# GNN edge pipeline: one source tile in every second two-group step is built on TensorE from an SBUF-resident three-part table; PSUM and SBUF buffers rearranged to make room

A Trainium2 kernel in Tile, reviewed for correctness before it was run.

## The reference

~~~python
import numpy as np
import jax
import jax.numpy as jnp
def _softmax(x, axis=-1):
    return jax.nn.softmax(x, axis=axis)
def _gelu(x):
    return jax.nn.gelu(x, approximate=True)
def _silu(x):
    return jax.nn.silu(x)
def _sigmoid(x):
    return jax.nn.sigmoid(x)
def _layernorm(x, axis=-1, eps=1e-05):
    m = jnp.mean(x, axis=axis, keepdims=True)
    v = jnp.var(x, axis=axis, keepdims=True)
    return (x - m) / jnp.sqrt(v + eps)
def _scatter_add(tgt, idx, src, axis=0):
    return tgt.at[idx].add(src)
def _segment_sum(src, seg, n):
    return jax.ops.segment_sum(src, seg, n)
kernel_name = 'mk_gnn_resnorm_d1_gnn_r8_220b8f'
def setup_inputs(seed: int=0):
    np.random.seed(seed)
    _w = jnp.asarray
    def _rec_inputs():
        import jax
        import jax.numpy as jnp
        _gk = jax.random.key(seed)
        x = -0.0005121 + 1.001 * jax.random.normal(jax.random.fold_in(_gk, 1), (6250, 64), jnp.float32)
        _s = jax.random.randint(jax.random.fold_in(_gk, 2), (100000,), 0, 6250, jnp.int32)
        _d = jax.random.randint(jax.random.fold_in(_gk, 3), (100000,), 0, 6250, jnp.int32)
        _loop = jnp.arange(6250, dtype=jnp.int32)
        src = jnp.concatenate([_s, _d, _loop])
        dst = jnp.concatenate([_d, _s, _loop])
        _o = jnp.argsort(dst, stable=True)
        src = src[_o]
        dst = dst[_o]
        edge_attr_64 = -8.16379e-05 + 0.999858 * jax.random.normal(jax.random.fold_in(_gk, 11), (206250, 64), jnp.float32)
        return (x, src, dst, edge_attr_64)
    x, src, dst, edge_attr_64 = _rec_inputs()
    def _L0_gnn_setup():
        import jax, jax.numpy as jnp
        import numpy as np
        N = 6250
        EG = 200000
        IN = 64
        OUT = 64
        H = 4
        D = OUT // H
        key = jax.random.key(seed)
        ks = jax.random.split(key, 12)
        s = 1.0 / np.sqrt(IN)
        return {'x': jax.random.normal(ks[0], (N, IN), jnp.float32), 'edge_attr': jax.random.normal(ks[1], (EG, IN), jnp.float32), 'edge_index': jax.random.randint(ks[2], (2, EG), 0, N, jnp.int32), 'Wq': jax.random.uniform(ks[3], (OUT, IN), jnp.float32, -s, s), 'bq': jax.random.uniform(ks[4], (OUT,), jnp.float32, -s, s), 'Wk': jax.random.uniform(ks[5], (OUT, IN), jnp.float32, -s, s), 'bk': jax.random.uniform(ks[6], (OUT,), jnp.float32, -s, s), 'We': jax.random.uniform(ks[7], (OUT, IN), jnp.float32, -s, s), 'be': jax.random.uniform(ks[8], (OUT,), jnp.float32, -s, s), 'Wv': jax.random.uniform(ks[9], (OUT, IN), jnp.float32, -s, s), 'bv': jax.random.uniform(ks[10], (OUT,), jnp.float32, -s, s)}
    _L0_gnn_all = _L0_gnn_setup()
    _L0_gnn_in = {k: v for k, v in _L0_gnn_all.items() if k in ('Wq', 'bq', 'Wk', 'bk', 'We', 'be', 'Wv', 'bv')}
    del _L0_gnn_all
    return {'x': x, 'src': src, 'dst': dst, 'edge_attr_64': edge_attr_64, 'L0_gnn_Wq': _L0_gnn_in['Wq'], 'L0_gnn_bq': _L0_gnn_in['bq'], 'L0_gnn_Wk': _L0_gnn_in['Wk'], 'L0_gnn_bk': _L0_gnn_in['bk'], 'L0_gnn_We': _L0_gnn_in['We'], 'L0_gnn_be': _L0_gnn_in['be'], 'L0_gnn_Wv': _L0_gnn_in['Wv'], 'L0_gnn_bv': _L0_gnn_in['bv']}
def reference(x, src, dst, edge_attr_64, L0_gnn_Wq, L0_gnn_bq, L0_gnn_Wk, L0_gnn_bk, L0_gnn_We, L0_gnn_be, L0_gnn_Wv, L0_gnn_bv):
    import jax
    import jax.numpy as jnp
    def _L0_gnn_ref(x, edge_attr, edge_index, Wq, bq, Wk, bk, We, be, Wv, bv):
        import jax, jax.numpy as jnp
        import numpy as np
        N = 6250
        EG = 200000
        IN = 64
        OUT = 64
        H = 4
        D = OUT // H
        n = x.shape[0]
        Qh = (x @ Wq.T + bq).reshape(n, H, D)
        Kh = (x @ Wk.T + bk).reshape(n, H, D)
        Vh = (x @ Wv.T + bv).reshape(n, H, D)
        Ee = (edge_attr @ We.T + be).reshape(-1, H, D)
        src = edge_index[0]
        dst = edge_index[1]
        score = (Kh[src] * Qh[dst] * (1.0 / np.sqrt(D)) * Ee).sum(-1)
        score = jnp.exp(jnp.clip(score, -5.0, 5.0))
        msg = Vh[src] * score[..., None]
        wV = jax.ops.segment_sum(msg, dst, num_segments=n)
        return wV.reshape(n, H * D)
    edge_index = jnp.stack([src, dst])
    x = _layernorm(x + _L0_gnn_ref(x, edge_attr_64, edge_index, L0_gnn_Wq, L0_gnn_bq, L0_gnn_Wk, L0_gnn_bk, L0_gnn_We, L0_gnn_be, L0_gnn_Wv, L0_gnn_bv), axis=-1)
    return x
_drawn_inputs = setup_inputs
def setup_inputs(seed=0):
    import zlib
    import numpy as np
    out = dict(_drawn_inputs(seed))
    spreads = {}
    factors = {'L0_gnn_bq': 2.919}
    for name, (base, spread) in spreads.items():
        noise = np.random.default_rng([zlib.crc32(name.encode()), seed]).standard_normal(out[name].shape)
        drawn = base * np.exp(spread * noise) if base else spread * noise
        out[name] = jnp.asarray(drawn.astype(out[name].dtype))
    for name, factor in factors.items():
        out[name] = (out[name] * factor).astype(out[name].dtype)
    return out
~~~

## The kernel before

This version passed the check below.

~~~python
from contextlib import ExitStack
import concourse.bass as bass
import concourse.tile as tile
from concourse import mybir
from concourse._compat import with_exitstack
F32 = mybir.dt.float32
BF16 = mybir.dt.bfloat16
I32 = mybir.dt.int32
AF = mybir.ActivationFunctionType
OP = mybir.AluOpType
AX = mybir.AxisListType
P = 128
N = 6250
C = 64
H = 4
D = C // H
E = 206250
T = -(-E // P)
G = 8
NG = -(-T // G)
STEPS = [(g, 2) for g in range(0, NG - 8, 2)] + [(g, 1) for g in range(NG - 8, NG)]
NS = len(STEPS)
NR2 = 112
LG = 4
RG = 16
NB = 50
NR = P * NB
RING = 8
STEP = 31
SLACK = 27
BATCHES = 16, 32, 47
KEYS = 26 * 8
W = 42
CB = 10
KVB = 5
XG = 4
PAD = N
SPARE = N + 1
TABLES = 4
BIG = N // P
REST = N - BIG * P
def tiles_of(g):
    return min(G, T - g * G)
def tiles_in(s):
    return sum(tiles_of(g) for g in groups_of(s))
def groups_of(s):
    return range(STEPS[s][0], STEPS[s][0] + STEPS[s][1])
def about_where(g):
    return STEP * g + g // 32
def layer_norm(nc, pool, acc, p, b):
    mean = pool.tile([P, b], F32, name="mean")[:p]
    nc.vector.tensor_reduce(mean, acc, axis=AX.X, op=OP.add)
    nc.vector.tensor_scalar(mean, mean, 1.0 / C, None, op0=OP.mult)
    nc.vector.tensor_sub(acc, acc, mean[:, :, None].to_broadcast([p, b, C]))
    sq = pool.tile([P, b, C], F32, name="sq")[:p]
    nc.scalar.activation(sq, acc, AF.Square)
    var = pool.tile([P, b], F32, name="var")[:p]
    nc.vector.tensor_reduce(var, sq, axis=AX.X, op=OP.add)
    nc.vector.tensor_scalar(var, var, 1.0 / C, 1e-5, op0=OP.mult, op1=OP.add)
    nc.scalar.activation(var, var, AF.Sqrt)
    nc.vector.reciprocal(var, var)
    nc.vector.tensor_mul(acc, acc, var[:, :, None].to_broadcast([p, b, C]))
@with_exitstack
def tile_gnn(ctx: ExitStack, tc: tile.TileContext, x, xT, wT, bias, beT, weT, eT, src, dst, dst_rows,
             out):
    nc = tc.nc
    consts = ctx.enter_context(tc.tile_pool(name="consts", bufs=1))
    dram = ctx.enter_context(tc.tile_pool(name="dram", bufs=1, space=bass.MemoryType.DRAM))
    ctx.enter_context(tc.manual_schedule())
    kv_tab = dram.tile([NR, 2 * C], F32, name="kv_tab")
    q3_tab = dram.tile([NR, 3 * C], BF16, name="q3_tab")
    kv_v = kv_tab.rearrange("(p b) c -> p b c", p=P)
    q3_v = q3_tab.rearrange("(p b) (i c) -> p b i c", p=P, i=3)
    src_i = consts.tile([P, T], I32, name="src_i")
    dst_i = consts.tile([P, T], I32, name="dst_i")
    kvs = [consts.tile([P, 2 * G, 2 * C], F32, name=f"kv{i}") for i in range(KVB)]
    def kv_of(g):
        s = max(s for s in range(NS) if STEPS[s][0] <= g)
        j = (g - STEPS[s][0]) * G
        return kvs[s % KVB][:, j:j + G, :]
    diff = consts.tile([P, P], I32, name="diff")
    nc.gpsimd.iota(diff, pattern=[[1, P]], base=0, channel_multiplier=-1)
    col_i = consts.tile([P, P], I32, name="col_i")
    nc.gpsimd.iota(col_i, pattern=[[1, P]], base=0, channel_multiplier=0)
    row_i = consts.tile([P, 1], I32, name="row_i")
    nc.gpsimd.iota(row_i, pattern=[[0, 1]], base=0, channel_multiplier=1)
    ident = consts.tile([P, P], F32, name="ident")
    ident_b = consts.tile([P, P], BF16, name="ident_b")
    row = consts.tile([P, 1], F32, name="row")
    row3 = consts.tile([P, 1], F32, name="row3")
    ones_b = consts.tile([3, P], BF16, name="ones_b")
    key = consts.tile([P, T], BF16, name="key")
    key_i = consts.tile([P, KEYS], I32, name="key_i")
    base = consts.tile([2, NR2], I32, name="base")
    above = consts.tile([P, 7, 32], F32, name="above")
    below = consts.tile([P, 7, 32], F32, name="below")
    key_rows = consts.tile([NR2, 2, G * P], BF16, name="key_rows")
    n_wide = consts.tile([1, 1], I32, name="n_wide")
    we_sb = consts.tile([P, 2 * C], F32, name="we_sb")
    be_p = consts.tile([3, G, C], BF16, name="be_p")
    acc = consts.tile([P, RING, 4, C], F32, name="acc")
    loads = ctx.enter_context(tc.tile_pool(name="loads", bufs=4))
    windows = ctx.enter_context(tc.tile_pool(name="windows", bufs=6))
    ET, QW, at = {}, {}, {}
    def fetch_edges(q):
        lo, hi = q * LG * G // 2, min((q + 1) * LG * G, T) // 2
        et = loads.tile([P, LG * G // 2, P], F32, name="et")
        nc.sync.dma_start(et[:, :hi - lo, :], eT[:, lo:hi, :])
        for g in range(q * LG, min((q + 1) * LG, NG)):
            ET[g] = et[:, (g % LG) * G // 2:(g % LG + 1) * G // 2, :]
    def fetch_queries(g):
        if g % RG == 0:
            for i in range(2):
                _, vs = nc.values_load_multi_w_load_instructions(
                    base[i:i + 1, g // 2:(g + RG) // 2], engines=[mybir.EngineType.SP], min_val=0,
                    max_val=N, skip_runtime_bounds_check_because="the least of some destinations")
                for k, v in enumerate(vs):
                    at[g + 2 * k + i] = v
        QW[g] = windows.tile([3 * W, C], BF16, name="qw")
        nc.sync.dma_start(QW[g], q3_tab[bass.ds(at[g], W), :].rearrange("n (i c) -> (n i) c", i=3))
    with tc.tile_pool(name="nodes", bufs=1) as nodes, \
            tc.tile_pool(name="chunks", bufs=3) as chunks, \
            tc.tile_pool(name="npsum", bufs=4, space=bass.MemoryType.PSUM) as npsum:
        nc.vector.memset(acc, 0.0)
        about_i = nodes.tile([NG // 2, 2], I32, name="about_i")
        nc.gpsimd.iota(about_i, pattern=[[STEP, 2]], base=0, channel_multiplier=2 * STEP)
        from_i = nodes.tile([P, 7, 32], I32, name="from_i")
        nc.gpsimd.iota(from_i, pattern=[[32 * STEP + 1, 7], [STEP, 32]], base=P - SLACK,
                       channel_multiplier=0)
        over_i = nodes.tile([P, 6], I32, name="over_i")
        nc.gpsimd.iota(over_i, pattern=[[-16, 6]], base=-16, channel_multiplier=1)
        three_i = nodes.tile([P, W], I32, name="three_i")
        nc.gpsimd.iota(three_i, pattern=[[-3, W]], base=-3, channel_multiplier=1)
        src_x = nodes.tile([P, XG * G], I32, name="src_x")
        nc.scalar.dma_start(src_x, src[:, :XG * G])
        w_sb = nodes.tile([C + 1, 3 * C], F32, name="w_sb")
        nc.sync.dma_start(w_sb[:C, :], wT)
        nc.sync.dma_start(w_sb[C:C + 1, :], bias)
        xT_sb = nodes.tile([C + 1, NR], F32, name="xT_sb")
        rows_i = nodes.tile([NR2, 2, G * P], I32, name="rows_i")
        for i in range(NB // CB):
            s = slice(i * CB * P, (i + 1) * CB * P)
            (nc.scalar, nc.sync)[i % 2].dma_start(xT_sb[:C, s], xT[:, s])
            nc.vector.memset(xT_sb[C:C + 1, s], 1.0)
            if i == 0:
                nc.vector.tensor_scalar(w_sb[:, :C], w_sb[:, :C], 1.0 / D ** 0.5, None, op0=OP.mult)
        wkv = nodes.tile([P, 2, 2 * C], F32, name="wkv")
        nc.vector.memset(wkv, 0.0)
        for i in range(2):
            nc.sync.dma_start(wkv[i * C:(i + 1) * C, i, :], wT[:, :2 * C])
        bkv = nodes.tile([3, 2 * C], F32, name="bkv")
        nc.sync.dma_start(bkv, bias[:, :2 * C].to_broadcast([3, 2 * C]))
        be_sb = nodes.tile([3, C], F32, name="be_sb")
        nc.sync.dma_start(be_sb, beT.to_broadcast([3, C]))
        nc.vector.memset(we_sb, 0.0)
        nc.sync.dma_start(we_sb[:C, :C], weT)
        nc.sync.dma_start(we_sb[C:, C:], weT)
        XS = [nodes.tile([P, G, C], F32, name=f"xs{g}") for g in range(XG)]
        for g in range(XG):
            for j in range(G):
                nc.gpsimd.indirect_dma_start(
                    out=XS[g][:, j, :], out_offset=None, in_=x[:, :],
                    in_offset=bass.IndirectOffsetOnAxis(ap=src_x[:, g * G + j:g * G + j + 1], axis=0))
        nc.vector.tensor_scalar(ident, diff, 0.0, None, op0=OP.is_equal)
        nc.vector.tensor_copy(ident_b, ident)
        nc.vector.tensor_copy(row, row_i)
        about = nodes.tile([NG // 2, 2], F32, name="about")
        nc.vector.tensor_copy(about, about_i)
        over = nodes.tile([P, 6], F32, name="over")
        nc.vector.tensor_scalar(over, over_i, -0.5, None, op0=OP.is_gt)
        more32 = nodes.tile([P, 1], F32, name="more32")
        nc.vector.tensor_reduce(more32, over, axis=AX.X, op=OP.add)
        nc.vector.tensor_scalar(about, about, more32[:NG // 2], None, op0=OP.add)
        three = nodes.tile([P, W], F32, name="three")
        nc.vector.tensor_scalar(three, three_i, -0.5, None, op0=OP.is_gt)
        nc.vector.tensor_reduce(row3, three, axis=AX.X, op=OP.add)
        nc.vector.tensor_scalar(row3, row3, 3.0, None, op0=OP.mult)
        nc.vector.memset(ones_b, 1.0)
        bkv_p = nodes.tile([3, G // 2, 2 * C], BF16, name="bkv_p")
        def three_parts(out_, values, n, times):
            part = nodes.tile([3, n], BF16, name="part", bufs=2)
            mask = nodes.tile([3, 1], F32, name="mask", bufs=2)
            cut = nodes.tile([3, n], F32, name="cut", bufs=2)
            nc.vector.memset(cut, 0.0)
            for i in range(3):
                nc.vector.tensor_copy(part, values)
                nc.vector.tensor_scalar(mask, row[:3], float(i), None, op0=OP.is_equal)
                nc.vector.scalar_tensor_tensor(cut, part, mask, cut, op0=OP.mult, op1=OP.add)
                if i < 2:
                    nc.vector.tensor_sub(values, values, part)
            nc.vector.tensor_copy(out_, cut[:, None, :].to_broadcast([3, times, n]))
        def weights():
            nc.vector.tensor_scalar(wkv[:, :, :C], wkv[:, :, :C], 1.0 / D ** 0.5, None, op0=OP.mult)
            nc.vector.tensor_scalar(bkv[:, :C], bkv[:, :C], 1.0 / D ** 0.5, None, op0=OP.mult)
            three_parts(bkv_p, bkv, 2 * C, G // 2)
        most = nodes.tile([NR2, 2], F32, name="most")
        least = nodes.tile([NR2, 2], F32, name="least")
        def destinations():
            turned = npsum.tile([2, NR2], F32, name="ps")
            nc.tensor.transpose(turned, least, ident[:NR2, :NR2])
            nc.vector.tensor_copy(base, turned)
            nc.vector.tensor_sub(most, most, least)
            nc.vector.tensor_scalar(most, most, W - 0.5, None, op0=OP.is_gt)
            off = nodes.tile([NG // 2, 2], F32, name="off")
            nc.vector.tensor_sub(about, least[:NG // 2], about)
            nc.vector.tensor_scalar(off, about, SLACK + 0.5, None, op0=OP.is_gt)
            nc.vector.tensor_add(most[:NG // 2], most[:NG // 2], off)
            nc.vector.tensor_scalar(off, about, -SLACK - 0.5, None, op0=OP.is_lt)
            nc.vector.tensor_add(most[:NG // 2], most[:NG // 2], off)
            wide = nodes.tile([NR2, 1], F32, name="wide")
            nc.vector.tensor_reduce(wide, most, axis=AX.X, op=OP.add)
            one = nodes.tile([NR2, 1], F32, name="one")
            nc.vector.memset(one, 1.0)
            for i in range(2):
                nc.vector.tensor_scalar(key_rows[:, i], rows_i[:, i], least[:, i:i + 1], 3.0,
                                        op0=OP.subtract, op1=OP.mult)
            return wide, one
        def masks():
            nc.vector.tensor_scalar(from_i, from_i, P - 1, None, op0=OP.bitwise_and)
            from_f = nodes.tile([P, 7, 32], F32, name="from_f")
            nc.vector.tensor_copy(from_f, from_i)
            nc.vector.tensor_scalar(above, from_f, row, None, op0=OP.is_le)
            nc.vector.tensor_scalar(below, from_f, row, None, op0=OP.is_gt)
        q3 = nodes.tile([P, NB, 3, C], BF16, name="q3")
        for i in range(NB // CB):
            bs = slice(i * CB, (i + 1) * CB)
            kv_sb = chunks.tile([P, CB, 2 * C], F32, name="kv_sb")
            for b in range(0, CB, 2):
                ps = npsum.tile([P, 2, 2 * C], F32, name="ps")
                for u in range(2):
                    c0 = (i * CB + b + u) * P
                    nc.tensor.matmul(ps[:, u, :], xT_sb[:, c0:c0 + P], w_sb[:, :2 * C], start=True,
                                     stop=True)
                nc.scalar.activation(kv_sb[:, b:b + 2, :], ps, AF.Copy)
            nc.sync.dma_start(kv_v[:, bs, :], kv_sb)
            if i == 0:
                nc.sync.dma_start(rows_i, dst_rows)
        nc.sync.dma_start(src_i, src)
        nc.sync.dma_start(dst_i, dst)
        for b in range(RING):
            nc.sync.dma_start(acc[:, b, 3, :], x[b * P:(b + 1) * P, :])
        for q in range(2):
            fetch_edges(q)
        weights()
        nc.vector.tensor_reduce(most, rows_i, axis=AX.X, op=OP.max)
        nc.vector.tensor_reduce(least, rows_i, axis=AX.X, op=OP.min)
        wide, one = destinations()
        late = []
        def rest_of_q():
            q, two = late.pop(0)
            nc.scalar.activation(q3[:, two, 1], q, AF.Copy)
            nc.vector.tensor_sub(q3[:, two, 2], q, q3[:, two, 1])
        for i in range(NB // CB):
            for b in range(0, CB, 2):
                two = slice(i * CB + b, i * CB + b + 2)
                ps = npsum.tile([P, 2, 2 * C], F32, name="ps")
                q = ps[:, :, :C]
                for u in range(2):
                    c0 = (i * CB + b + u) * P
                    nc.tensor.matmul(q[:, u, :], xT_sb[:, c0:c0 + P], w_sb[:, 2 * C:], start=True,
                                     stop=True)
                nc.scalar.activation(q3[:, two, 0], q, AF.Copy)
                nc.vector.tensor_sub(q, q, q3[:, two, 0])
                late.append((q, two))
                if len(late) > 1:
                    rest_of_q()
            if late and b == CB - 2:
                rest_of_q()
            bs = slice(i * CB, (i + 1) * CB)
            nc.sync.dma_start(q3_v[:, bs], q3[:, bs])
        three_parts(be_p, be_sb, C, G)
        masks()
        pw = npsum.tile([1, 1], F32, name="ps")
        nc.tensor.matmul(pw, wide, one, start=True, stop=True)
        nc.vector.tensor_copy(n_wide, pw)
        for g in range(4):
            fetch_queries(g)
        for g in range(XG):
            for h in range(2):
                tp = npsum.tile([P, 2, P], F32, name="tp", bufs=2)
                for u in range(2):
                    j = 4 * h + 2 * u
                    nc.tensor.transpose(tp[:, u, :],
                                        XS[g][:, j:j + 2, :].rearrange("p j c -> p (j c)"), ident)
                xe = nodes.tile([P, 2, P], F32, name="xe", bufs=2)
                nc.scalar.activation(xe, tp, AF.Copy)
                pv = npsum.tile([P, 4, 2 * C], F32, name="pv", bufs=2)
                nc.tensor.matmul(pv, ones_b, bkv_p, start=True, stop=False, skip_group_check=True)
                for u in range(2):
                    nc.tensor.matmul(pv[:, 2 * u:2 * u + 2, :], xe[:, u, :], wkv, start=False,
                                     stop=u == 1, skip_group_check=True)
                nc.scalar.activation(kv_of(g)[:, 4 * h:4 * h + 4, :], pv, AF.Copy)
    def edge_values(pe, et, n):
        nc.tensor.matmul(pe[:, :n, :], ones_b, be_p[:, :n, :], start=True, stop=False,
                         skip_group_check=True)
        for u in range(n // 2):
            nc.tensor.matmul(pe[:, 2 * u:2 * u + 2, :], et[:, u, :], we_sb, start=False,
                             stop=u == n // 2 - 1, skip_group_check=True)
    def keys(t0):
        n = min(KEYS, T - t0)
        nc.vector.tensor_scalar(key_i[:, :n], dst_i[:, t0:t0 + n], P - 1, None, op0=OP.bitwise_and)
        nc.vector.tensor_copy(key[:, t0:t0 + n], key_i[:, :n])
    def gather_kv(g, j):
        t = g * G + j
        nc.gpsimd.indirect_dma_start(
            out=kv_of(g)[:, j, :], out_offset=None, in_=kv_tab[:, :],
            in_offset=bass.IndirectOffsetOnAxis(ap=src_i[:, t:t + 1], axis=0))
    for g in range(XG, 2 * KVB - 2):
        for j in range(G):
            gather_kv(g, j)
    rv = nc.values_load(n_wide[0:1, 0:1], min_val=0, max_val=NR2 * 4)
    with tc.If(rv == 0) as branch:
        with tc.tile_pool(name="work", bufs=2) as work, \
                tc.tile_pool(name="accp", bufs=1) as accp, \
                tc.tile_pool(name="fixed", bufs=1, space=bass.MemoryType.PSUM) as fixed, \
                tc.tile_pool(name="psum", bufs=1, space=bass.MemoryType.PSUM) as psum:
            TO, OH, PE, PQ, M3, PA = ({} for _ in range(6))
            small = fixed.tile([P, P + 2 * G * H], F32, name="small")
            col, score_all = small[:, :P], small[:, P:]
            nc.vector.tensor_copy(col, col_i)
            def gather(s):
                for g in groups_of(s):
                    for j in range(tiles_of(g)):
                        gather_kv(g, j)
            def spread(g):
                pb = psum.tile([P, G, P], F32, name="pb")
                for b in range(0, tiles_of(g), 4):
                    nc.tensor.matmul(pb[:, b:b + 4, :],
                                     ident_b[:NR2, g // 2:g // 2 + 1].to_broadcast([NR2, P]),
                                     key_rows[:, g % 2, b * P:(b + 4) * P], start=True, stop=True)
                return pb
            def edges(s, k):
                g = STEPS[s][0] + k
                if k == 0:
                    PE[s] = psum.tile([P, 2 * G, C], F32, name="pe")
                edge_values(PE[s][:, k * G:(k + 1) * G], ET[g], tiles_of(g))
            def onehot_rows(g, pb):
                n = tiles_of(g)
                TO[g] = work.tile([3 * W, G, P], BF16, name="to", bufs=3)
                nc.vector.tensor_scalar(TO[g][:, :n, :], pb[:3 * W, :n, :], row3[:3 * W], None,
                                        op0=OP.is_equal)
            def onehot_edges(s):
                n, t0 = tiles_in(s), STEPS[s][0] * G
                OH[s] = work.tile([P, 2 * G, P], BF16, name="of")
                nc.vector.tensor_tensor(OH[s][:, :n, :], col[:, None, :].to_broadcast([P, n, P]),
                                        key[:, t0:t0 + n, None].to_broadcast([P, n, P]),
                                        op=OP.is_equal)
            def queries(s):
                PQ[s] = psum.tile([P, 2 * G, C], F32, name="pq")
                for g in groups_of(s):
                    for j in range(tiles_of(g)):
                        nc.tensor.matmul(PQ[s][:, (g - STEPS[s][0]) * G + j, :], TO[g][:, j, :], QW[g],
                                         start=True, stop=True)
            def products(s):
                n = tiles_in(s)
                prod = work.tile([P, 2 * G, C], F32, name="prod")
                nc.vector.tensor_mul(prod[:, :n, :], kvs[s % KVB][:, :n, :C], PQ[s][:, :n, :])
                nc.vector.tensor_mul(prod[:, :n, :], prod[:, :n, :], PE[s][:, :n, :])
                return prod
            def scores(s, prod):
                n = tiles_in(s)
                score = score_all[:, :n * H].rearrange("p (g h) -> p g h", h=H)
                nc.vector.tensor_reduce(score, prod[:, :n, :].rearrange("p g (h d) -> p g h d", h=H),
                                        axis=AX.X, op=OP.add)
                nc.vector.tensor_scalar(score, score, -5.0, 5.0, op0=OP.max, op1=OP.min)
                nc.scalar.activation(score, score, AF.Exp)
                return score
            def message(s, score):
                n = tiles_in(s)
                M3[s] = work.tile([P, 2 * G, 3, C], BF16, name="msg3")
                msg = PQ[s]
                nc.vector.tensor_mul(msg[:, :n, :].rearrange("p g (h d) -> p g h d", h=H),
                                     kvs[s % KVB][:, :n, C:].rearrange("p g (h d) -> p g h d", h=H),
                                     score[:, :, :, None].to_broadcast([P, n, H, D]))
                nc.scalar.activation(M3[s][:, :n, 0, :], msg[:, :n, :], AF.Copy)
                return msg
            def message_rest(s, msg):
                n = tiles_in(s)
                nc.vector.tensor_sub(msg[:, :n, :], msg[:, :n, :], M3[s][:, :n, 0, :])
                nc.scalar.activation(M3[s][:, :n, 1, :], msg[:, :n, :], AF.Copy)
            def message_last(s, msg):
                n = tiles_in(s)
                nc.vector.tensor_sub(M3[s][:, :n, 2, :], msg[:, :n, :], M3[s][:, :n, 1, :])
            def sums(s):
                n = tiles_in(s)
                PA[s] = fixed.tile([P, 3, C], F32, name="pa")
                for j in range(n):
                    nc.tensor.matmul(PA[s], OH[s][:, j, :], M3[s][:, j], start=j == 0, stop=j == n - 1)
            def mask_of(mask, s):
                g = STEPS[s][0]
                return mask[:, g // 32, g % 32:g % 32 + 1]
            def first_row(s):
                return about_where(STEPS[s][0]) - SLACK
            def add(s):
                b = first_row(s) // P
                for k, mask in ((b, above), (b + 1, below)):
                    if 0 <= k < BIG + 1:
                        slot = acc[:, k % RING, :3]
                        nc.vector.scalar_tensor_tensor(slot, PA[s], mask_of(mask, s), slot,
                                                       op0=OP.mult, op1=OP.add)
            B = BIG + 1
            y = accp.tile([P, B, C], F32, name="y")
            stats = accp.tile([P, B, 2], F32, name="stats")
            rstd = accp.tile([P, B], F32, name="rstd")
            due = {b: min([s for s in range(NS) if first_row(s) >= (b + 1) * P] + [NS])
                   for b in range(B)}
            assert due[B - 3] <= NS - 4 and due[B - 2] < NS and first_row(NS - 1) // P == B - 1
            assert BATCHES[-1] == B - 2
            def close(b):
                slot = acc[:, b % RING]
                nc.vector.tensor_reduce(y[:, b, :], slot.rearrange("p i c -> p c i"), axis=AX.X,
                                        op=OP.add)
                if b + RING < B:
                    nc.vector.memset(slot[:, :3], 0.0)
                    n = P if b + RING < BIG else REST
                    nc.sync.dma_start(slot[:n, 3], x[(b + RING) * P:(b + RING) * P + n, :])
            def spreads(b):
                six = work.tile([P, 6], F32, name="six")
                nc.vector.bn_stats(six, y[:, b, :])
                nc.vector.bn_aggr(stats[:, b, :], six)
            def roots(lo, hi):
                nc.vector.tensor_scalar(rstd[:, lo:hi], stats[:, lo:hi, 1], 1e-5, None, op0=OP.add)
                nc.scalar.activation(rstd[:, lo:hi], rstd[:, lo:hi], AF.Sqrt)
            def scales(lo, hi):
                nc.vector.reciprocal(rstd[:, lo:hi], rstd[:, lo:hi])
            def norm(b):
                nc.vector.tensor_scalar(y[:, b, :], y[:, b, :], stats[:, b, 0:1], rstd[:, b:b + 1],
                                        op0=OP.subtract, op1=OP.mult)
                n = P if b < BIG else REST
                nc.sync.dma_start(out[b * P:b * P + n, :], y[:n, b, :])
            def last_add(s):
                t = work.tile([P, C], F32, name="t")
                nc.vector.tensor_reduce(t, PA[s].rearrange("p i c -> p c i"), axis=AX.X, op=OP.add)
                nc.vector.scalar_tensor_tensor(y[:, B - 1, :], t, mask_of(above, s), y[:, B - 1, :],
                                               op0=OP.mult, op1=OP.add)
            closed, scaled, normed = 0, 0, 0
            keys(0)
            for k, g in enumerate(groups_of(0)):
                onehot_rows(g, spread(g))
                edges(0, k)
            onehot_edges(0)
            for s in range(NS):
                more = s + 1 < NS
                for g in groups_of(s):
                    if g % LG == 0 and g + 2 * LG < NG:
                        fetch_edges(g // LG + 2)
                if s + 2 < NS:
                    for g in groups_of(s + 2):
                        fetch_queries(g)
                queries(s)
                nexts = list(groups_of(s + 1)) if more else []
                if more:
                    pb = spread(nexts[0])
                if s:
                    sums(s - 1)
                prod = products(s)
                if more:
                    edges(s + 1, 0)
                score = scores(s, prod)
                if more:
                    onehot_rows(nexts[0], pb)
                    if nexts[1:]:
                        pb = spread(nexts[1])
                        edges(s + 1, 1)
                msg = message(s, score)
                if s + KVB - 1 < NS:
                    gather(s + KVB - 1)
                if nexts[1:]:
                    onehot_rows(nexts[1], pb)
                if s and not more:
                    add(s - 1)
                    close(B - 2)
                message_rest(s, msg)
                if more:
                    if nexts[0] * G % KEYS == 0:
                        keys(nexts[0] * G)
                    onehot_edges(s + 1)
                else:
                    spreads(B - 2)
                message_last(s, msg)
                if more:
                    if s:
                        add(s - 1)
                    while closed < B - 2 and due[closed] <= s:
                        close(closed)
                        spreads(closed)
                        closed += 1
                    if closed in BATCHES and closed > scaled:
                        roots(scaled, closed)
                        scales(scaled, closed)
                        scaled = closed
                    for _ in range(3):
                        if normed < scaled:
                            norm(normed)
                            normed += 1
            assert normed == B - 2
            sums(NS - 1)
            roots(B - 2, B - 1)
            close(B - 1)
            scales(B - 2, B - 1)
            norm(B - 2)
            last_add(NS - 1)
            spreads(B - 1)
            roots(B - 1, B)
            scales(B - 1, B)
            norm(B - 1)
    with branch.Else():
        sums = [dram.tile([NR, C], F32, name=f"sums{i}") for i in range(TABLES)]
        with tc.tile_pool(name="gconsts", bufs=1) as gc, \
                tc.tile_pool(name="gloads", bufs=3) as loads, \
                tc.tile_pool(name="ggath", bufs=4) as gath, \
                tc.tile_pool(name="gwork", bufs=2) as work, \
                tc.tile_pool(name="gpsum", bufs=2, space=bass.MemoryType.PSUM) as psum:
            zeros = gc.tile([P, NB * C], F32, name="zeros")
            nc.vector.memset(zeros, 0.0)
            for s in sums:
                nc.scalar.dma_start(s.rearrange("(p n) c -> p (n c)", p=P), zeros)
            q_tab = dram.tile([NR, C], F32, name="q_tab")
            q_sb = gc.tile([P, NB, C], F32, name="q_sb")
            parts = gc.tile([P, NB, 3, C], BF16, name="parts")
            nc.sync.dma_start(parts, q3_v)
            nc.vector.tensor_add(q_sb, parts[:, :, 1], parts[:, :, 2])
            nc.vector.tensor_add(q_sb, q_sb, parts[:, :, 0])
            nc.sync.dma_start(q_tab.rearrange("(p b) c -> p b c", p=P), q_sb)
            upto = gc.tile([P, P], F32, name="upto")
            nc.vector.tensor_scalar(upto, diff, 0.0, None, op0=OP.is_le)
            spare = gc.tile([P, 1], F32, name="spare")
            nc.vector.tensor_scalar(spare, row, float(SPARE), None, op0=OP.add)
            dst_f = gc.tile([P, T], F32, name="dst_f")
            nc.vector.tensor_copy(dst_f, dst_i)
            dst_s = gc.tile([P, T], F32, name="dst_s")
            nc.vector.tensor_scalar(dst_s, dst_f, spare, None, op0=OP.subtract)
            ET, Q, AGG, IDX = {}, {}, {}, {}
            def load(g):
                n = tiles_of(g) // 2
                ET[g] = loads.tile([P, G // 2, P], F32, name="get")
                nc.sync.dma_start(ET[g][:, :n, :], eT[:, g * G // 2:g * G // 2 + n, :])
            def gather(g, j):
                if j == 0:
                    Q[g] = gath.tile([P, G, C], F32, name="gq")
                t = g * G + j
                if g >= 2 * KVB - 2:
                    gather_kv(g, j)
                nc.gpsimd.indirect_dma_start(
                    out=Q[g][:, j, :], out_offset=None, in_=q_tab[:, :],
                    in_offset=bass.IndirectOffsetOnAxis(ap=dst_i[:, t:t + 1], axis=0))
            def scatter(g, j):
                nc.gpsimd.indirect_dma_start(
                    out=sums[(g * G + j) % TABLES][:, :],
                    out_offset=bass.IndirectOffsetOnAxis(ap=IDX[g][:, j:j + 1], axis=0),
                    in_=AGG[g][:, j, :], in_offset=None, compute_op=OP.add)
            def compute(g):
                n = tiles_of(g)
                t0 = g * G
                same = work.tile([P, G, P], F32, name="same")
                count = work.tile([P, G], F32, name="count")
                for b in range(n // 4):
                    pb = psum.tile([P, 4, P], F32, name="gpb")
                    for i in range(4):
                        t = t0 + 4 * b + i
                        nc.tensor.transpose(pb[:, i, :], dst_f[:, t:t + 1].to_broadcast([P, P]), ident)
                    for i in range(4):
                        j = 4 * b + i
                        nc.vector.scalar_tensor_tensor(
                            same[:, j, :], pb[:, i, :], dst_f[:, t0 + j:t0 + j + 1], upto,
                            op0=OP.is_equal, op1=OP.mult, accum_out=count[:, j:j + 1])
                rows = work.tile([P, G], F32, name="rows")
                nc.vector.scalar_tensor_tensor(rows[:, :n], count[:, :n], 1.0, dst_s[:, t0:t0 + n],
                                               op0=OP.is_equal, op1=OP.mult)
                IDX[g] = work.tile([P, G], I32, name="idx", bufs=3)
                nc.vector.tensor_scalar(IDX[g][:, :n], rows[:, :n], spare, None, op0=OP.add)
                pe = psum.tile([P, G, C], F32, name="gpe")
                edge_values(pe, ET[g], n)
                prod = work.tile([P, G, C], F32, name="gprod")
                nc.vector.tensor_mul(prod[:, :n, :], kv_of(g)[:, :n, :C], Q[g][:, :n, :])
                nc.vector.tensor_mul(prod[:, :n, :], prod[:, :n, :], pe[:, :n, :])
                score = work.tile([P, G, H], F32, name="gscore")
                nc.vector.tensor_reduce(score[:, :n, :],
                                        prod[:, :n, :].rearrange("p g (h d) -> p g h d", h=H),
                                        axis=AX.X, op=OP.add)
                nc.vector.tensor_scalar(score[:, :n, :], score[:, :n, :], -5.0, 5.0,
                                        op0=OP.max, op1=OP.min)
                nc.scalar.activation(score[:, :n, :], score[:, :n, :], AF.Exp)
                AGG[g] = work.tile([P, G, C], F32, name="agg", bufs=3)
                msg = work.tile([P, G, C], F32, name="gmsg")
                nc.vector.tensor_mul(msg[:, :n, :].rearrange("p g (h d) -> p g h d", h=H),
                                     kv_of(g)[:, :n, C:].rearrange("p g (h d) -> p g h d", h=H),
                                     score[:, :n, :, None].to_broadcast([P, n, H, D]))
                pa = psum.tile([P, G, C], F32, name="gpa")
                for j in range(n):
                    nc.tensor.matmul(pa[:, j, :], same[:, j, :], msg[:, j, :], start=True, stop=True)
                nc.scalar.activation(AGG[g][:, :n, :], pa[:, :n, :], AF.Copy)
            for g in range(2):
                load(g)
                for j in range(tiles_of(g)):
                    gather(g, j)
            for g in range(NG + 1):
                if g + 2 < NG:
                    load(g + 2)
                if g < NG:
                    compute(g)
                for j in range(G):
                    if g + 2 < NG and j < tiles_of(g + 2):
                        gather(g + 2, j)
                    if g and j < tiles_of(g - 1):
                        scatter(g - 1, j)
        with tc.tile_pool(name="last", bufs=1) as last:
            B = BIG + 1
            def both(move, side, ap):
                move(side[:, :BIG, :], ap[:P * BIG, :].rearrange("(p n) c -> p n c", p=P))
                move(side[:REST, BIG, :], ap[P * BIG:N, :])
            acc = last.tile([P, B, C], F32, name="gacc")
            nc.vector.memset(acc[:, BIG, :], 0.0)
            both(nc.sync.dma_start, acc, x)
            for i, s in enumerate(sums):
                part = last.tile([P, B, C], F32, name="part", bufs=2)
                nc.vector.memset(part[:, BIG, :], 0.0)
                both((nc.sync, nc.scalar)[i % 2].dma_start, part, s)
                nc.vector.tensor_add(acc, acc, part)
            layer_norm(nc, last, acc, P, B)
            nc.sync.dma_start(out[:P * BIG, :].rearrange("(p n) c -> p n c", p=P), acc[:, :BIG, :])
            nc.sync.dma_start(out[P * BIG:N, :], acc[:REST, BIG, :])
def kernel(x, src, dst, edge_attr_64, L0_gnn_Wq, L0_gnn_bq, L0_gnn_Wk, L0_gnn_bk,
           L0_gnn_We, L0_gnn_be, L0_gnn_Wv, L0_gnn_bv):
    import numpy as np
    import concourse.bacc as bacc
    from concourse.bass_utils import run_bass_kernel_spmd
    def padded(a, n, value=0):
        a = np.asarray(a)
        return np.concatenate([a, np.full((n - a.shape[0], *a.shape[1:]), value, a.dtype)])
    def whole(a):
        return np.ascontiguousarray(np.asarray(a))
    x = whole(x)
    edges = padded(edge_attr_64, P * T).reshape(T // 2, 2, P, C)
    arrays = {
        "in_x": x,
        "in_xT": whole(padded(x, NR).reshape(P, NB, C).transpose(2, 1, 0)).reshape(C, NR),
        "in_wT": whole(np.concatenate([np.asarray(w).T for w in (L0_gnn_Wk, L0_gnn_Wv, L0_gnn_Wq)], 1)),
        "in_bias": np.concatenate([np.asarray(b) for b in (L0_gnn_bk, L0_gnn_bv, L0_gnn_bq)])[None],
        "in_be": whole(L0_gnn_be)[None],
        "in_weT": whole(np.asarray(L0_gnn_We).T),
        "in_eT": whole(edges.transpose(1, 3, 0, 2)).reshape(P, T // 2, P),
        "in_src": whole(padded(src, P * T).reshape(T, P).T),
        "in_dst": whole(padded(dst, P * T, PAD).reshape(T, P).T),
        "in_dst_rows": padded(dst, NR2 * 2 * G * P, PAD).reshape(NR2, 2, G * P),
    }
    nc = bacc.Bacc("TRN2", target_bir_lowering=False, num_devices=1)
    args = [nc.dram_tensor(n, a.shape, mybir.dt.from_np(a.dtype), kind="ExternalInput").ap()
            for n, a in arrays.items()]
    args.append(nc.dram_tensor("out", (N, C), F32, kind="ExternalOutput").ap())
    with tile.TileContext(nc) as tc:
        tile_gnn(tc, *args)
    return run_bass_kernel_spmd(nc, [arrays], core_ids=[0]).results[0]["out"]
~~~

## The change

The change takes work off the GpSimd gather queue. During steps 2 to 14 the key/value table is read back into SBUF and split into three bf16 parts whose sum restores the fp32 value. From step 16 on, one 128-edge tile of every second two-group step is produced by one-hot matmuls over the 50 node blocks instead of an indirect DMA. To find space, `pa` moves into the `small` PSUM bank, `pick` takes the freed bank, `LG` drops to 2 and `prod` becomes single-buffered.

~~~diff
--- before.py
+++ after.py
@@ -20,9 +20,9 @@
 NG = -(-T // G)
 STEPS = [(g, 2) for g in range(0, NG - 8, 2)] + [(g, 1) for g in range(NG - 8, NG)]
 NS = len(STEPS)
 NR2 = 112
-LG = 4
+LG = 2
 RG = 16
 NB = 50
 NR = P * NB
 RING = 8
@@ -33,8 +33,13 @@
 W = 42
 CB = 10
 KVB = 5
 XG = 4
+TB = 4
+T0 = 2
+M0 = 16
+MA = 16
+AHEAD = 3
 PAD = N
 SPARE = N + 1
 TABLES = 4
 BIG = N // P
@@ -44,8 +49,9 @@
 def tiles_in(s):
     return sum(tiles_of(g) for g in groups_of(s))
 def groups_of(s):
     return range(STEPS[s][0], STEPS[s][0] + STEPS[s][1])
+PICKED = [s + AHEAD for s in range(M0, NS, 2) if s + AHEAD < NS and STEPS[s + AHEAD][1] == 2]
 def about_where(g):
     return STEP * g + g // 32
 def layer_norm(nc, pool, acc, p, b):
     mean = pool.tile([P, b], F32, name="mean")[:p]
@@ -89,8 +95,9 @@
     row = consts.tile([P, 1], F32, name="row")
     row3 = consts.tile([P, 1], F32, name="row3")
     ones_b = consts.tile([3, P], BF16, name="ones_b")
     key = consts.tile([P, T], BF16, name="key")
+    node_i = consts.tile([P, NB], I32, name="node_i")
     key_i = consts.tile([P, KEYS], I32, name="key_i")
     base = consts.tile([2, NR2], I32, name="base")
     above = consts.tile([P, 7, 32], F32, name="above")
     below = consts.tile([P, 7, 32], F32, name="below")
@@ -99,9 +106,9 @@
     we_sb = consts.tile([P, 2 * C], F32, name="we_sb")
     be_p = consts.tile([3, G, C], BF16, name="be_p")
     acc = consts.tile([P, RING, 4, C], F32, name="acc")
     loads = ctx.enter_context(tc.tile_pool(name="loads", bufs=4))
-    windows = ctx.enter_context(tc.tile_pool(name="windows", bufs=6))
+    windows = ctx.enter_context(tc.tile_pool(name="windows", bufs=8))
     ET, QW, at = {}, {}, {}
     def fetch_edges(q):
         lo, hi = q * LG * G // 2, min((q + 1) * LG * G, T) // 2
         et = loads.tile([P, LG * G // 2, P], F32, name="et")
@@ -126,8 +133,9 @@
         nc.gpsimd.iota(about_i, pattern=[[STEP, 2]], base=0, channel_multiplier=2 * STEP)
         from_i = nodes.tile([P, 7, 32], I32, name="from_i")
         nc.gpsimd.iota(from_i, pattern=[[32 * STEP + 1, 7], [STEP, 32]], base=P - SLACK,
                        channel_multiplier=0)
+        nc.gpsimd.iota(node_i, pattern=[[1, NB]], base=0, channel_multiplier=NB)
         over_i = nodes.tile([P, 6], I32, name="over_i")
         nc.gpsimd.iota(over_i, pattern=[[-16, 6]], base=-16, channel_multiplier=1)
         three_i = nodes.tile([P, W], I32, name="three_i")
         nc.gpsimd.iota(three_i, pattern=[[-3, W]], base=-3, channel_multiplier=1)
@@ -314,15 +322,56 @@
                 tc.tile_pool(name="accp", bufs=1) as accp, \
                 tc.tile_pool(name="fixed", bufs=1, space=bass.MemoryType.PSUM) as fixed, \
                 tc.tile_pool(name="psum", bufs=1, space=bass.MemoryType.PSUM) as psum:
             TO, OH, PE, PQ, M3, PA = ({} for _ in range(6))
-            small = fixed.tile([P, P + 2 * G * H], F32, name="small")
-            col, score_all = small[:, :P], small[:, P:]
+            small = fixed.tile([P, P + 2 * G * H + 3 * C], F32, name="small")
+            col, score_all, pa = small[:, :P], small[:, P:P + 2 * G * H], small[:, P + 2 * G * H:]
+            pa = pa.rearrange("p (i c) -> p i c", i=3)
             nc.vector.tensor_copy(col, col_i)
+            parts = accp.tile([P, NB, 3, 2 * C], BF16, name="parts")
+            node = accp.tile([P, NB], F32, name="node")
+            nc.vector.tensor_copy(node, node_i)
+            src_f = accp.tile([P, len(PICKED)], F32, name="src_f")
+            t0 = STEPS[PICKED[0]][0] * G + 2 * G - 1
+            nc.vector.tensor_copy(
+                src_f, src_i[:, t0:t0 + 4 * G * (len(PICKED) - 1) + 1:4 * G])
+            pick = fixed.tile([P, 4 * P], F32, name="pick")
+            from_b, rows3 = pick[:, :P], pick[:, P:].rearrange("p (i c) -> p i c", i=3)
+            HOT = {}
+            def table_parts(b):
+                n = min(TB, NB - b)
+                raw = work.tile([P, TB, 2 * C], F32, name="raw", bufs=1)
+                nc.sync.dma_start(raw[:, :n], kv_v[:, b:b + n, :])
+                rest = pick[:, :n * 2 * C].rearrange("p (b c) -> p b c", b=n)
+                nc.scalar.activation(rest, raw[:, :n], AF.Copy)
+                nc.scalar.activation(parts[:, b:b + n, 0], raw[:, :n], AF.Copy)
+                return rest
+            def table_parts_rest(b, rest):
+                n = min(TB, NB - b)
+                nc.vector.tensor_sub(rest, rest, parts[:, b:b + n, 0])
+                nc.scalar.activation(parts[:, b:b + n, 1], rest, AF.Copy)
+                nc.vector.tensor_sub(parts[:, b:b + n, 2], rest, parts[:, b:b + n, 1])
+            def sources(k):
+                nc.tensor.transpose(from_b, src_f[:, k:k + 1].to_broadcast([P, P]), ident)
+            def hots(half):
+                HOT[half] = work.tile([P, NB // 2, P], BF16, name="hot", bufs=1)
+                bs = slice(half * NB // 2, (half + 1) * NB // 2)
+                nc.vector.tensor_tensor(HOT[half], from_b[:, None, :].to_broadcast([P, NB // 2, P]),
+                                        node[:, bs, None].to_broadcast([P, NB // 2, P]),
+                                        op=OP.is_equal)
+            def picks(half, lo, hi):
+                for i in range(lo, hi):
+                    b = half * NB // 2 + i
+                    nc.tensor.matmul(rows3, HOT[half][:, i, :], parts[:, b], start=b == 0,
+                                     stop=b == NB - 1)
+            def picked(k):
+                nc.vector.tensor_reduce(kvs[PICKED[k] % KVB][:, 2 * G - 1, :],
+                                        rows3.rearrange("p i c -> p c i"), axis=AX.X, op=OP.add)
             def gather(s):
                 for g in groups_of(s):
                     for j in range(tiles_of(g)):
-                        gather_kv(g, j)
+                        if not (s in PICKED and g == STEPS[s][0] + 1 and j == G - 1):
+                            gather_kv(g, j)
             def spread(g):
                 pb = psum.tile([P, G, P], F32, name="pb")
                 for b in range(0, tiles_of(g), 4):
                     nc.tensor.matmul(pb[:, b:b + 4, :],
@@ -352,9 +401,9 @@
                         nc.tensor.matmul(PQ[s][:, (g - STEPS[s][0]) * G + j, :], TO[g][:, j, :], QW[g],
                                          start=True, stop=True)
             def products(s):
                 n = tiles_in(s)
-                prod = work.tile([P, 2 * G, C], F32, name="prod")
+                prod = work.tile([P, 2 * G, C], F32, name="prod", bufs=1)
                 nc.vector.tensor_mul(prod[:, :n, :], kvs[s % KVB][:, :n, :C], PQ[s][:, :n, :])
                 nc.vector.tensor_mul(prod[:, :n, :], prod[:, :n, :], PE[s][:, :n, :])
                 return prod
             def scores(s, prod):
@@ -382,9 +431,9 @@
                 n = tiles_in(s)
                 nc.vector.tensor_sub(M3[s][:, :n, 2, :], msg[:, :n, :], M3[s][:, :n, 1, :])
             def sums(s):
                 n = tiles_in(s)
-                PA[s] = fixed.tile([P, 3, C], F32, name="pa")
+                PA[s] = pa
                 for j in range(n):
                     nc.tensor.matmul(PA[s], OH[s][:, j, :], M3[s][:, j], start=j == 0, stop=j == n - 1)
             def mask_of(mask, s):
                 g = STEPS[s][0]
@@ -452,8 +501,15 @@
                 if more:
                     pb = spread(nexts[0])
                 if s:
                     sums(s - 1)
+                k, half = (s - M0) // 2, (s - M0) % 2
+                picking = s >= M0 and k < len(PICKED)
+                if picking:
+                    picks(half, 0, MA)
+                making = (s - T0) * TB
+                if 0 <= making < NB:
+                    rest = table_parts(making)
                 prod = products(s)
                 if more:
                     edges(s + 1, 0)
                 score = scores(s, prod)
@@ -461,8 +517,12 @@
                     onehot_rows(nexts[0], pb)
                     if nexts[1:]:
                         pb = spread(nexts[1])
                         edges(s + 1, 1)
+                if picking:
+                    picks(half, MA, NB // 2)
+                if s >= M0 - 1 and half and k + 1 < len(PICKED):
+                    sources(k + 1)
                 msg = message(s, score)
                 if s + KVB - 1 < NS:
                     gather(s + KVB - 1)
                 if nexts[1:]:
@@ -492,8 +552,14 @@
                     for _ in range(3):
                         if normed < scaled:
                             norm(normed)
                             normed += 1
+                if 0 <= making < NB:
+                    table_parts_rest(making, rest)
+                if picking and half:
+                    picked(k)
+                if s >= M0 - 1 and (half == 0 and picking or half and k + 1 < len(PICKED)):
+                    hots(1 - half)
             assert normed == B - 2
             sums(NS - 1)
             roots(B - 2, B - 1)
             close(B - 1)
~~~

## The check

The check is the build for the chip, then a run in the instruction-level simulator with its race detector on. The run must end, and the outputs must be finite and agree with the reference within bounds. The ways it can end:

A. it passes
B. a data race: two accesses to the same memory (SBUF, PSUM or DRAM) that nothing orders, a PSUM bank conflict among them
C. a semaphore race: a wait that different increments can meet, or an increment or clear that is not ordered with a wait and can change what the wait sees
D. deadlock or hang: instructions wait on each other for ever, whether the build finds the cycle, the simulator stops, or the run times out
E. NaN or inf turns up in an output or on the way
F. wrong values: finite, but they differ from the reference by more than the check allows
G. a read of memory that was never written or still holds another tile's data, or an access out of bounds
H. the build refuses the kernel: no space, an operand or instruction that the hardware rules do not allow, or a check of the builder such as low-precision accumulation
I. the chip stops the program with an error

## The review, before the run

**PSUM space.** `small` is 128+64+192 = 384 fp32, or 1536 B, which is one bank. `pick` is 512 fp32, exactly one bank. `pb`, `pe` and `pq` take two banks each, so all 8 are used and none is exceeded. `rows3` fills bytes 512 to 2047 of its bank.

**Accumulation bits in `pick`.** This is the riskiest area. The `rows3` group opens at `start=b == 0` in an even step and closes at `stop=b == NB - 1` in the next. A transpose into `from_b` clears written bits over the whole bank, so it must not fall inside that group. `sources(k + 1)` runs only when `half` is 1, after `picks(half, MA, NB // 2)` has issued the stop. The Trainium skill's PSUM page says such a start clears bits and keeps data, so `picked(k)` still reads good sums afterwards. The next group's start comes one step later, behind that read.

`hots(1)` reads `from_b` while the group is open. It reads other columns, bank tracking on the single tile `pick` orders it against both halves of the picks, and no bit changes. A simulator check that forbids any read in a bank with an open group would object, so this place deserves the least trust.

**`rest` against `from_b`.** `making = (s - T0) * TB` covers 0 to 48 at s = 2..14. The last slice has n = 2, so all 50 blocks are written. `sources(0)` first runs at s = 15, after `table_parts_rest` of step 14.

**`small`.** `sums` now starts groups in the bank holding `col` and the scores. Their data survive, and nothing else on TensorE writes that bank. `add(s - 1)` reads `pa` in step s, before `sums(s)` is issued in step s+1. Col reads, the Exp and the matmuls share one tile and are serialised by bank.

**Indices.** NS = 105 and `PICKED` is 19, 21, …, 95, which is 39 entries. The source tile is (38+4k+1)·8+7 = 319+32k. The slice starts at 319, steps by 32 and ends before 1536, giving 39 columns. `node_i` is 50p+b, matching `"(p b) c -> p b c"`. Slot column 15 is group +1, j = 7, exactly the gather that is skipped.

**kv slots.** `picked(k)` runs at s = 17+2k and writes step s+2's slot. That slot was last read in step s-3, and its other columns were gathered in step s-2. Step 19's gather runs at step 15 and skips the column, which `picked(0)` fills at step 17. The last pick runs at s = 93 for step 95. No column is left stale.

**Single-slot tiles.** `hot` has one slot. `hots(1)` follows the last use of `HOT[0]` in its step, and `hots(0)` follows the last use of `HOT[1]`. `raw` and `prod` wait only on earlier instructions. Every wait points backwards in written order, so no cycle appears.

**Edge loads with LG = 2.** Step s fetches q = s+2 while `edges(s+1)` needs q = s+1. The tail fetches q = 99 at g = 194 and q = 100 at g = 196, the latter with 6 of 8 pairs, and group 201 uses only pairs 4 and 5. Four slots are enough.

**SBUF.** Constants, loads and windows come to about 94 KB, `work` about 40 KB and `accp` about 52 KB with `parts` at 38,400 B. The total is near 186 KB, below the roughly 208 KiB the SBUF page gives as usable.

**Operands.** Each VectorE instruction takes at most one PSUM tensor input. Narrow outputs go to SBUF only. The broadcast transpose copies a form already in the fallback branch. The stepped slice of `src_i` is a new form and carries a small build risk.

**Numerics.** The one-hot is exact, node ids are exact in fp32, and three bf16 parts restore the fp32 value to rounding. Padded table rows are finite.

**Fallback branch.** It gathers the picked tiles itself and rebinds `parts` only after the first branch has been traced.

Chances: A 81%, B 3%, C 1%, D 2%, E 1%, F 3%, G 3%, H 5%, I 1%.

Forecast: A.

## The result

The version passed the check. It also gave the right result on a Trainium2 chip.

## An earlier try

An earlier version of this change gave wrong values:

~~~text
output 0 (6250, 64): relative error 1.508e-01 (under 2e-2 is asked for); farthest at (3852, 32): 2.6955223083496094 for -2.4995174407958984
~~~

From that version to this one:

~~~diff
--- before.py
+++ after.py
@@ -35,7 +35,7 @@
 KVB = 5
 XG = 4
 TB = 4
-T0 = 3
+T0 = 2
 M0 = 16
 MA = 16
 AHEAD = 3
~~~

## Which parts matter

Each of these was run through the same check:

- the change without its part at lines 103 to 130 (from `windows = ctx.enter_context(tc.tile_pool(name="windows", bufs=6))`) of the kernel before: was refused by the build ("  line 716, in kernel: with tile.TileContext(nc) as tc:")
- the change without its part at lines 356 to 386 (from `prod = work.tile([P, 2 * G, C], F32, name="prod")`) of the kernel before: was refused by the build ("ValueError: Not enough space for pool "psum" with 12 kb per partition, max_allocated=0 in MemoryType.PSUM. There was 5 banks left /   Pool allocated at kernel.py:324 /   line 718, in kernel: tile_gnn(tc, *args)")

## Why

**The shared columns of `pick`.** An earlier try decides this one. It differed only in `T0 = 3` and gave wrong values.

`rest = pick[:, :n * 2 * C]` and `from_b = pick[:, :P]` are the same PSUM columns for two purposes. With `making = (s - T0) * TB` and `T0 = 2`, the table is split in steps 2 to 14. `table_parts_rest(making, rest)` for blocks 48 and 49 ends in step 14. `sources(k + 1)` first runs in step 15, where `half` is 1 and `k` is -1. The margin is one step.

With `T0 = 3` the last slice falls in step 15:
- `table_parts(48)` fills 256 columns.
- `sources(0)` then writes source ids over the first 128, which are exactly block 48.
- `table_parts_rest` subtracts `parts[:, 48, 0]` from those ids, in place.

Parts 1 and 2 of block 48 are then built from ids, for every later pick. `hots(0)` and `hots(1)` of the first picked tile also compare against the altered `from_b`, so few or none of its edges match.

The size of the error fits. Picked tiles hold 39 × 128 = 4992 edges, and about one in 50, some 100, has a source in block 48. They end in at most about 100 of the 6250 rows, fewer where two share a row. If the reported figure is a ratio of norms, rows uncorrelated with the reference would give at most roughly sqrt(0.016 × 2) = 0.18, beside the measured 1.508e-01. Row 3852, at about 33 edges per node, lies near tile 993, and 319 + 32·21 = 991 is a picked tile. So the harm reached far past the first picked tile, 319. All the accesses were ordered; the order was the wrong one.

**The bank budget.** The run without the part at lines 356 to 386 was refused: "Not enough space for pool "psum" with 12 kb per partition" and "5 banks left". `pb`, `pe` and `pq` need six banks. `small`, `pick` and a separate `pa` would take three of eight. `PA[s] = pa`, inside `small`, makes six fit. That run also put back the second buffer of `prod`.

**The accumulation in `rows3`.** It opens at `start=b == 0` and stays open into the next step. The transpose into `from_b` is issued only when `half` is 1, behind `picks(half, MA, NB // 2)`, whose last matmul closes the sum. The start in that transpose clears written bits over the bank but keeps data, as the Trainium skill's PSUM page states, so `picked(k)` afterwards reads whole sums. On the chip, by that page's rule, a `sources` call between the two halves would make the next matmul overwrite the partial sum instead of adding to it (not run). `hots(1)` reads `from_b` while the sum is open and changes no bit; the pass shows that the check accepts this.

**`pa` beside `col` and the scores.** Nothing else on TensorE writes `small`, and `add(s - 1)` precedes `sums(s)` in the written order, so neither the sums nor `col` are lost.

**The skipped gather column.** `picked(k)` in step 17 + 2k fills column 15 of the slot for step 19 + 2k. The gather of step 15 + 2k leaves that column out, and step 14 + 2k was the slot's last reader.

**Not settled.** The refusal without the part at lines 103 to 130 prints only a line of `kernel`. That part holds both `bufs=8` for `windows` and the iota that writes `node_i`. A `node_i` that is read and never written is the likelier cause, since three steps of two windows fit in six; no run separates them. Other values of `M0`, `MA` and `AHEAD` were not run.

## On a chip

A simulator pass alone would leave open whether the chip's written bits and bank accesses behave as modelled, with `rows3` open across two steps in the bank of `from_b`, and `pa` in the bank of `col` and the scores. The reported right result on a Trainium2 chip answers that for these inputs; the bit and collision rules rest on the Trainium skill's PSUM page. Nothing shown tells how many chip runs there were.

## The review in hindsight

The review was right. The deciding step is the paragraph "`rest` against `from_b`", where it counted s = 2..14 for the splitting and found that "`sources(0)` first runs at s = 15, after `table_parts_rest` of step 14". The earlier try fails exactly there: with `T0 = 3` the two meet in step 15.

It closed that place in three sentences and did not say that the margin is a single step. It gave "least trust" to the read of `from_b` during the open group, which turned out to be allowed. The count was sound, but the ranking put the more fragile place lower.

The bank count of eight was also right, and the refused build without the `pa` move confirms it.

The SBUF sum was an estimate; the build accepted the whole.

## What to carry to other kernels

When one PSUM tile serves two purposes in different phases of a pipelined loop, compute the last trip of the first use and the first trip of the second from the constants, and place both within the trip. Automatic ordering can make such an overlap a clean overwrite, which then shows as wrong values rather than as a race, as in the earlier try here. When a bank holds an accumulation that stays open across trips, check that no other TensorE start or transpose in that bank falls between its first and last matmul. Add up the banks of all pools before giving a new tile a bank of its own.
